# A change to a kernel

A Trainium2 kernel in Tile. Each change is traced through the code before it is run; then its result is given, and at the end why.

## The inputs

From the reference program:

~~~python
kernel_name = 'mk_decoder_postln_d2_seqx_r4_f333b7'
~~~

The reference program's inputs, by name, type and shape:

~~~text
x: float32 [4, 512, 512]
ctx_1024: float32 [4, 512, 256]
fside_BxSx2_0: float32 [4, 512, 2]
L0_attn_Wq: float32 [512, 512]
L0_attn_bq: float32 [512]
L0_attn_Wk: float32 [512, 512]
L0_attn_bk: float32 [512]
L0_attn_Wv: float32 [512, 512]
L0_attn_bv: float32 [512]
L0_attn_Wo: float32 [512, 512]
L0_attn_bo: float32 [512]
L0_xattn_Wq: float32 [128, 256]
L0_xattn_bq: float32 [128]
L0_xattn_Wk: float32 [128, 256]
L0_xattn_bk: float32 [128]
L0_ffn_down_w: float32 [512, 256]
L0_ffn_down_b: float32 [256]
L0_ffn_up_w: float32 [256, 512]
L0_ffn_up_b: float32 [512]
L0_ffn_router_w: float32 [512, 8]
L0_ffn_router_b: float32 [8]
L0_ffn_shared_w1: float32 [256, 256]
L0_ffn_shared_b1: float32 [256]
L0_ffn_shared_w2: float32 [256, 256]
L0_ffn_shared_b2: float32 [256]
L0_ffn_core_w: float32 [512, 512]
L0_ffn_core_b: float32 [512]
L0_ffn_e0_w1: float32 [256, 256]
L0_ffn_e0_b1: float32 [256]
L0_ffn_e0_w2: float32 [256, 256]
L0_ffn_e0_b2: float32 [256]
L0_ffn_e1_w1: float32 [256, 512]
L0_ffn_e1_b1: float32 [512]
L0_ffn_e1_w2: float32 [512, 256]
L0_ffn_e1_b2: float32 [256]
L0_ffn_e2_w1: float32 [256, 768]
L0_ffn_e2_b1: float32 [768]
L0_ffn_e2_w2: float32 [768, 256]
L0_ffn_e2_b2: float32 [256]
L0_ffn_e3_w1: float32 [256, 1024]
L0_ffn_e3_b1: float32 [1024]
L0_ffn_e3_w2: float32 [1024, 256]
L0_ffn_e3_b2: float32 [256]
L0_ffn_e4_w1: float32 [256, 256]
L0_ffn_e4_b1: float32 [256]
L0_ffn_e4_w2: float32 [256, 256]
L0_ffn_e4_b2: float32 [256]
L0_ffn_e5_w1: float32 [256, 512]
L0_ffn_e5_b1: float32 [512]
L0_ffn_e5_w2: float32 [512, 256]
L0_ffn_e5_b2: float32 [256]
L0_ffn_e6_w1: float32 [256, 768]
L0_ffn_e6_b1: float32 [768]
L0_ffn_e6_w2: float32 [768, 256]
L0_ffn_e6_b2: float32 [256]
L0_ffn_e7_w1: float32 [256, 1024]
L0_ffn_e7_b1: float32 [1024]
L0_ffn_e7_w2: float32 [1024, 256]
L0_ffn_e7_b2: float32 [256]
L1_attn_Wqkv: float32 [512, 3072]
L1_attn_Wo: float32 [2048, 512]
L1_xattn_Wq: float32 [512, 512]
L1_xattn_Wkv: float32 [256, 1024]
L1_xattn_Wout: float32 [512, 512]
L1_xattn_bout: float32 [512]
L1_ffn_w_gate: float32 [2048, 512]
L1_ffn_w_up: float32 [2048, 512]
L1_ffn_w_down: float32 [512, 2048]
~~~

## The kernel

This version passes the check below. Parts that the changes do not touch are left out, as marked.

~~~python
from contextlib import ExitStack
import numpy as np
import concourse.bass as bass
import concourse.tile as tile
from concourse import mybir
# ... lines 6 to 11 stand in the diff
PSUM = bass.MemoryType.PSUM
P = 128
B, S, F = 4, 512, 512
T = B * S
CTX = 256
L = 256
HID = [256, 512, 768, 1024, 256, 512, 768, 1024]
N_EXP = len(HID)
COST_LAMBDA = 1e-07
H1 = 16
D1 = 128
INNER = 2048
LN_EPS = 1e-05
Q_EPS = 1e-05
MASK_NEG = -2.3819763e38
ROUND = 12582912.0
TWO_PI_HI = 6.28125
TWO_PI_LO = float(np.float64(2 * np.pi) - 6.28125)
# ... lines 30 to 36 stand in the diff
R_BV, R_BO, R_CORE, R_UP, R_OUT = range(5)
def _constants():
    c = np.zeros((P, N_CONST), np.float32)
    r = np.arange(P)
    c[r, C_ID + r] = 1.0
    c[r ^ 1, C_PERM + r] = 1.0
    c[:, C_MASK:C_MASK + P] = np.where(r[None, :] > r[:, None], np.float32(MASK_NEG), np.float32(0.0))
    e = np.arange(N_EXP)
    c[:, C_LT:C_LT + 64] = (e[None, :] < e[:, None]).astype(np.float32).reshape(1, 64)
    c[:, C_COST:C_COST + 8] = np.float32(COST_LAMBDA) * np.array([2 * L * h for h in HID], np.float32)
    c[:, C_EVEN] = (r // 16) % 2 == 0
    c[:, C_ODD] = (r // 16) % 2 == 1
    c[:, C_ROW0] = r % 32 == 16
    c[:, C_ROW1] = r % 32 == 0
    c[:, C_SEL:C_SEL + P] = r[:, None] % 32 == r[None, :] % 16
    half = 4
    freqs = np.float32(10000.0) ** (-np.arange(half, dtype=np.float32) / np.float32(half))
    f = freqs[(r % 8) // 2]
    c[:, C_FC] = f
# ... lines 56 to 70 stand in the diff
    wp = ctx.enter_context(tc.tile_pool(name="weights", bufs=10))
    xp = ctx.enter_context(tc.tile_pool(name="resid", bufs=1))
    cp = ctx.enter_context(tc.tile_pool(name="const", bufs=1))
# ... lines 74 to 79 stand in the diff
        pools.clear()
        for name, (bufs, space) in space_of.items():
            kind = {"space": PSUM} if space else {}
            pools[name] = held.enter_context(tc.tile_pool(name=name, bufs=bufs, **kind))
    WIDE = {"pp": (1, False), "ps_s": (3, True), "ps_t": (2, True), "ps_m": (3, True)}
    ctx.callback(held.close)
    V, A, G, PE = nc.vector, nc.scalar, nc.gpsimd, nc.tensor
    def act(tag, free, bufs=1, dtype=F32):
        return ap.tile([P, *free], dtype, tag=tag, name=tag, bufs=bufs)
    def tmp(dtype=F32):
        return tp.tile([P, 512], dtype, tag="tmp", name="tmp")
    def small(n, tag, bufs=2):
        return sp.tile([P, n], F32, tag=tag, name=tag, bufs=bufs)
    def prob(tag, free, bufs, dtype=F32):
        return pools["pp"].tile([P, *free], dtype, tag=tag, name=tag, bufs=bufs)
    def pss():
        return pools["ps_s"].tile([P, 512], F32, tag="s", name="ps_s")
    def pst(dtype=F32):
        if "ps_t" not in pools:
            return psm(dtype)
        return pools["ps_t"].tile([P, 512], dtype, tag="t", name="ps_t")
    def psm(dtype=F32):
        return pools["ps_m"].tile([P, 512], dtype, tag="m", name="ps_m")
    def psb():
        return pools["ps_b"].tile([P, 2, 512], F32, tag="b", name="ps_b")
    def weight(free=(2048,), dtype=F32):
        return wp.tile([P, *free], dtype, tag="w", name="w")
    def load(src, free):
        w = weight(free)
        nc.sync.dma_start(w, src)
        return w
    def rows(w):
        return w.rearrange("(k p) n -> p k n", p=P)
    def tk(t):
        return slice(t * P, (t + 1) * P)
    def cols(b):
        return slice(b * S, (b + 1) * S)
    def mm(ps, lhs, rhs):
        n = len(lhs)
        for i, (x, y) in enumerate(zip(lhs, rhs)):
            PE.matmul(ps, lhsT=x, rhs=y, start=(i == 0), stop=(i == n - 1))
    kc = cp.tile([P, N_CONST], F32, tag="kc", name="kc")
    nc.sync.dma_start(kc, a["k_cols"])
    bc = cp.tile([P, N_COLS], F32, tag="bc", name="bc")
    nc.sync.dma_start(bc, a["b_cols"])
    pos_of = cp.tile([2 * B, P], F32, tag="pos_of", name="pos_of")
    nc.sync.dma_start(pos_of, a["k_pos"])
    ident = kc[:, C_ID:C_ID + P]
    perm = kc[:, C_PERM:C_PERM + P]
    causal_mask = kc[:, C_MASK:C_MASK + P]
    identb = cp.tile([P, P], BF16, tag="identb", name="identb")
    V.tensor_copy(identb, ident)
    ones = cp.tile([P, P], F32, tag="ones", name="ones")
    G.memset(ones, 1.0)
    def bias_row(i):
        t = ap.tile([P, 512], F32, tag="bias", name="bias", bufs=2)
        nc.sync.dma_start(t, a["b_rows"][i].partition_broadcast(P))
        return t
    def load_xt(b):
        xt = act("xT", [4, S])
        nc.sync.dma_start(xt, rows(a["xT"])[:, :, cols(b)])
        return xt
    xt0 = load_xt(0)
    w_q = load(rows(a["L0_attn_Wq"]), (4, F))
    w_k = load(rows(a["L0_attn_Wk"]), (4, F))
    w_v = load(rows(a["L0_attn_Wv"]), (4, F))
    bv = bias_row(R_BV)
    w_o = load(rows(a["L0_attn_Wo"]), (4, F))
    bo = bias_row(R_BO)
    X = []
    for t in range(T // P):
        x = xp.tile([P, F], F32, tag=f"x{t}", name=f"x{t}")
        nc.sync.dma_start(x, a["x"][tk(t), :])
        X.append(x)
    w_x0 = weight((2, 2, P))
    nc.sync.dma_start(w_x0[:, 0], rows(a["L0_xattn_WqT"]))
    nc.sync.dma_start(w_x0[:, 1], rows(a["L0_xattn_WkT"]))
    def layernorm(b):
        mv = small(8, "mv")
        for i in range(4):
            st = sp.tile([P, 6], F32, tag="bn", name="bn")
            V.bn_stats(st, X[4 * b + i])
            V.bn_aggr(mv[:, 2 * i:2 * i + 2], st)
        rstd = small(4, "rstd")
        A.activation(rstd, mv.rearrange("p (t s) -> p t s", s=2)[:, :, 1], AF.Sqrt, bias=LN_EPS)
        V.reciprocal(rstd, rstd)
        for i in range(4):
            x = X[4 * b + i]
            V.tensor_scalar(x, x, mv[:, 2 * i:2 * i + 1], rstd[:, i:i + 1], ALU.subtract, ALU.mult)
    def transposed(b):
        xt = act("xT", [4, S])
        for k in range(4):
            pt = pst()
            for t in range(4):
                PE.transpose(pt[:, tk(t)], X[4 * b + t][:, tk(k)], ident)
            if k % 2:
                V.tensor_copy(xt[:, k, :], pt)
            else:
                A.copy(xt[:, k, :], pt)
        return xt
    def softmax_scores(q, k, causal=False):
        ps, sums, nmax = [], small(4, "sums", 3), small(4, "nmax", 3)
# ... lines 182 to 193 left out
    def softmax_transposed(scored, causal=False):
        ps, sums = scored
# ... lines 196 to 200 left out
        for c in range(4):
            lo = c if causal else 0
            pt = pst()
# ... lines 204 to 212 left out
    def pipelined(heads, first, second):
        held = None
        for h in heads:
            got = first(h)
            if held is not None:
                second(*held)
            held = (h, got)
        second(*held)
    def add_projection(b, lhs, rhs):
        for t in range(4):
            ps = psm()
            mm(ps, [x[:, tk(t)] for x in lhs], rhs)
            V.tensor_tensor(X[4 * b + t], X[4 * b + t], ps, ALU.add)
    def chunks(w):
        return [w[:, k, :] for k in range(w.shape[1])]
    def l0_attn(xt0):
        open_pools({"pp": (1, False), "ps_s": (4, True), "ps_t": (2, True), "ps_m": (2, True)})
        scale = 1.0 / float(np.sqrt(8.0))
        pairs = [(b, m) for b in range(B) for m in range(4)]
        st, qk, acc, soft, turned = {"xt": xt0}, {}, {}, {}, {}
# ... lines 233 to 271 left out
        def normalise(n, qi):
            probs, sums, _ = soft[n]
# ... lines 274 to 277 left out
        def turn(n, qi, i):
            if (n, i) not in turned:
                turned[n, i] = prob(f"PT{i}", [4, S], 1)
            p, pt = soft[n][0][qi, i], pst()
            for c in range(4):
                PE.transpose(pt[:, tk(c)], p[:, tk(c)], ident)
            dst = turned[n, i][:, :, tk(qi)]
            src = pt.rearrange("p (c q) -> p c q", c=4)
            if i:
                A.copy(dst, src)
            else:
                V.tensor_copy(dst, src)
        def values(n):
# ... lines 291 to 294 left out
            for c in range(4):
                for i in range(2):
                    h = 2 * m + i
                    PE.matmul(av[half(i), :], lhsT=st["v"][:, c, 64 * h:64 * h + 64],
                              rhs=turned[n, i][:, c, :], start=(c == 0), stop=(c == 3))
            A.copy(st["ft"][:, m, :], av)
            del turned[n, 0], turned[n, 1], soft[n]
        N = len(pairs)
        for n in range(2):
            for step in range(4):
                project(n, step)
# ... lines 306 to 311 left out
        for n, (b, m) in enumerate(pairs):
            for step in range(4):
                turn(n, step, 0)
                if n + 1 < N:
                    scores(n + 1, step)
                turn(n, step, 1)
                if n + 2 < N:
                    project(n + 2, step)
                if n + 1 < N and step:
                    normalise(n + 1, step - 1)
            if m == 1 and b + 1 < B:
                st["xt"] = load_xt(b + 1)
            values(n)
            if n + 1 < N:
                normalise(n + 1, 3)
            if m == 3:
                if b + 1 < B:
                    prep_values(b + 1)
                add_projection(b, chunks(st["ft"]), chunks(w_o))
                layernorm(b)
    l0_attn(xt0)
    open_pools(WIDE)
    def load_ctx(b):
        c = prob("ctx", [2, S], 1)
        nc.sync.dma_start(c, rows(a["ctxT"])[:, :, cols(b)])
        return c
    def l0_xattn(b):
        c = load_ctx(b)
        q, k = prob("q", [S], 3), prob("k", [S], 3)
        ps = psm()
        mm(ps, chunks(w_x0[:, 0]), chunks(c))
        V.tensor_scalar(q, ps, bc[:, B_XQ:B_XQ + 1], None, ALU.add)
        ps = psm()
        mm(ps, chunks(w_x0[:, 1]), chunks(c))
        A.activation(k, ps, AF.Identity, bias=bc[:, B_XK:B_XK + 1])
        scored = softmax_scores(q, k)
        xt = transposed(b)
# ... lines 349 to 362 left out
        pos = ap.tile([2 * B, S], F32, tag="bias", name="pos", bufs=2)
        for b in range(B):
            nc.sync.dma_start(pos[2 * b:2 * b + 2, :], a["posT"][:, cols(b)])
        ps = psm()
        PE.matmul(ps, lhsT=pos_of, rhs=pos, start=True, stop=True)
        sine(turns[0], ps, kc[:, C_FC:C_FC + 1], float(np.pi / 2))
        sine(turns[1], ps, kc[:, C_FS:C_FS + 1], 0.0)
    def load_ffn0():
        core = load(rows(a["L0_ffn_core_w"]), (4, F))
# ... lines 372 to 374 left out
        nc.sync.dma_start(down, rows(a["L0_ffn_down_w"]))
        nc.sync.dma_start(up, rows(a["L0_ffn_up_w"]))
        rw = cp.tile([P, 4, N_EXP], F32, tag="rw", name="rw")
        nc.sync.dma_start(rw, rows(a["L0_ffn_router_w"]))
        rb = cp.tile([P, N_EXP], F32, tag="rb", name="rb")
        nc.sync.dma_start(rb, a["L0_ffn_router_b"].partition_broadcast(P))
        return core, down, up, rw, rb
    def load_expert(e):
        name = f"L0_ffn_e{e}" if e < N_EXP else "L0_ffn_shared"
        hid = HID[e] if e < N_EXP else L
        n1, n2 = 2 * hid, hid // P * L
        if n1 + n2 <= 2048:
            w = weight()
            w1, w2 = w[:, :n1], w[:, n1:n1 + n2]
        else:
            w1, w2 = weight()[:, :n1], weight()[:, :n2]
        w1 = w1.rearrange("p (k n) -> p k n", k=2)
        w2 = w2.rearrange("p (k n) -> p k n", n=L)
        nc.sync.dma_start(w1, rows(a[name + "_w1"]))
        nc.sync.dma_start(w2, rows(a[name + "_w2"]))
        return w1, w2
    core_w, down_w, up_w, rw, rb = load_ffn0()
    order = [N_EXP, *range(N_EXP)]
# ... lines 398 to 552 stand in the diff
            V.scalar_tensor_tensor(y[0:64], ps[64:128], scale, sin[64:128], ALU.mult, ALU.mult)
            V.scalar_tensor_tensor(y[64:128], ps[0:64], scale, sin[0:64], ALU.mult, ALU.mult)
            G.tensor_tensor(dst, x, y, ALU.add)
        heads = [(b, h) for b in range(B) for h in range(H1)]
        st, qs, ks, ps_q, ps_sm = {}, {}, {}, {}, {}
        def prep_values(b):
            v = prob("v", [4, F], 1)
            for t in range(4):
                ps = psm()
                mm(ps, [st["xt"][:, k, tk(t)] for k in range(4)], chunks(wv))
                A.copy(v[:, t, :], ps)
            st["v"] = v
        def keys(n):
            b, h = heads[n]
            if h % 4 == 0:
                ps = psm()
                mm(ps, [wk[:, k, tk(h // 4)] for k in range(4)], chunks(st["xt"]))
                ks[b, h // 4] = prob("k", [S], 3)
                rope(ks[b, h // 4], ps, 1.0)
# ... lines 572 to 593 left out
        def normalise(n, qi):
            probs, sums, _ = ps_sm[n]
# ... lines 596 to 598 left out
        def turn(n, c):
            probs = ps_sm[n][0]
            pt = pst()
            for qi in range(c, 4):
                PE.transpose(pt[:, tk(qi)], probs[qi][:, tk(c)], ident)
            sb = prob("PT", [S], 6)
            if c % 2:
                V.tensor_copy(sb[:, c * P:], pt[:, c * P:])
            else:
                A.copy(sb[:, c * P:], pt[:, c * P:])
            return sb
# ... lines 610 to 633 left out
        for n, (b, h) in enumerate(heads):
# ... lines 635 to 637 left out
            for i in range(4):
                qi = 3 - i
                if n + 1 < N:
                    scores(n + 1, qi)
                if n + 2 < N:
                    queries(n + 2, i)
                pts.append(turn(n, i))
                if n + 1 < N and i:
                    normalise(n + 1, qi + 1)
            values(n, pts)
            if n + 1 < N:
# ... lines 649 to 654 stand in the diff
                layernorm(b)
                if b + 1 < B:
                    prep_values(b + 1)
    quant = {}
    EARLY, MIDDLE, LATE = range(3)
    def quantized(plan, name, n, sums_at, rounds_at):
        src = rows(a[name])
        per = 2048 // n
        got = {}
        def chunk(c):
            got["w"] = load(src[:, per * c:per * (c + 1), :], (per, n))
        def half(w, i):
            return w.rearrange("p k n -> p (k n)")[:, 1024 * i:1024 * i + 1024]
        def add_up(c, i):
            if c == 0 and i == 0:
                got["part"] = small(8, "part", 1)
            V.tensor_reduce(got["part"][:, 2 * c + i:2 * c + i + 1], half(got["w"], i), AX.X, ALU.add,
                            apply_absolute_value=True)
        def scale_of():
            row = small(1, "one", 8)
            V.tensor_reduce(row, got["part"], AX.X, ALU.add)
            ps = pst()
            PE.matmul(ps[:, :1], lhsT=ones, rhs=row, start=True, stop=True)
            scale = cp.tile([P, 1], F32, tag=f"ws_{name}", name="ws")
            V.tensor_scalar(scale, ps[:, :1], 1.0 / (F * INNER), Q_EPS, ALU.mult, ALU.add)
            got["inv"] = cp.tile([P, 1], F32, tag=f"wi_{name}", name="wi")
            V.reciprocal(got["inv"], scale)
            wq = got["wq"] = [weight((2 * per, n), BF16) for _ in range(2)]
# ... lines 683 to 695 left out
    def l1_xattn():
        even, odd = kc[:, C_EVEN:C_EVEN + 1], kc[:, C_ODD:C_ODD + 1]
        mask = (even, odd)
        one_row = (kc[:, C_ROW0:C_ROW0 + 1], kc[:, C_ROW1:C_ROW1 + 1])
        st, qk, pts, avs, kept, vv, maxes = {}, {}, {}, {}, {}, [], []
        def strip(i):
            return slice(32 * i, 32 * i + 32)
        def load_batch(b):
            own = weight((4, S))
# ... lines 705 to 713 left out
        def turn_residual(b, k):
            if k == 0:
                st["xt"] = act("xT", [4, S])
            pt = psm()
# ... lines 718 to 739 left out
        def rotate(what):
            cos, sin = st["rope"]
# ... lines 742 to 758 left out
        def row_maxes(g, qi, half, s):
            at = maxes[g % 2][:, qi, :].rearrange("p (i c) -> p i c", c=32)
            V.tensor_reduce(at[:, 2 * half:2 * half + 2, 16 * (1 - g % 2)], s, AX.X, ALU.max, negate=True)
        def turn_maxes(g):
            pt, q = psm(), qk["q", g]
# ... lines 764 to 792 left out
        def invert_sums():
            pt = psm()
# ... lines 795 to 797 left out
            of = pt.rearrange("p (q i u c) -> p q i u c", q=4, u=2, c=16)
# ... lines 799 to 855 left out
        for name, n, steps in (("L1_ffn_gateT", INNER, (2, 19)), ("L1_ffn_upT", INNER, (35, 52)),
                               ("L1_ffn_downT", F, (68, 110))):
            quantized(plan, name, n, *steps)
        def begin(i):
# ... lines 860 to 874 left out
        def run():
# ... lines 876 to 883 left out
            N = 32 * B
            for step in range(min(x for x, _ in todo), max(x for x, _ in todo) + 1):
                ahead, now, past = step + 5, step, step - 1
                for half in range(2):
                    if 0 <= ahead < N:
                        s1 = psb()
                        first_pass(ahead // 4, ahead % 4, half, s1)
                    if 0 <= now < N:
                        s2 = psb()
                        second_pass(now // 4, now % 4, 1 - half, s2)
                    if 0 <= ahead < N:
                        row_maxes(ahead // 4, ahead % 4, half, s1)
                    if 0 <= now < N:
                        exponentials(now // 4, now % 4, 1 - half, s2)
                    if half == 0:
                        for f, args in todo.get((step, EARLY), ()):
                            f(*args)
                        if 0 <= past < N:
                            values(past // 4, past % 4)
                        for f, args in todo.get((step, MIDDLE), ()):
                            f(*args)
                for f, args in todo.get((step, LATE), ()):
# ... lines 906 to 912 stand in the diff
        wg, sg = quant["L1_ffn_gateT"]
        wu, su = quant["L1_ffn_upT"]
        wd, sd = quant["L1_ffn_downT"]
        def quantize(x, scratch, xq, s):
            V.tensor_reduce(s, x, AX.X, ALU.max, apply_absolute_value=True)
            V.tensor_scalar(s, s, 1.0 / 127.0, Q_EPS, ALU.mult, ALU.add)
            inv = small(1, "one", 8)
            V.reciprocal(inv, s)
            V.tensor_scalar(scratch, x, inv, ROUND, ALU.mult, ALU.add)
            A.activation(xq, scratch, AF.Copy, bias=-ROUND)
        def flipped(dst, src, n):
            for c in range(n // 4):
                pt = pst(BF16)
                for i in range(4):
                    PE.transpose(pt[:, tk(i)], src[:, tk(4 * c + i)], identb)
                V.tensor_copy(dst[:, 4 * c:4 * c + 4, :], pt.rearrange("p (k n) -> p k n", k=4))
        def first(t):
            s = small(1, "one", 8)
            xq, xqt = tmp(BF16), prob("q", [4, P], 3, BF16)
            quantize(X[t], tmp(), xq, s)
            flipped(xqt, xq, 4)
            gs, us = small(1, "one", 8), small(1, "one", 8)
            V.tensor_tensor(gs, s, sg, ALU.mult)
            V.tensor_tensor(us, s, su, ALU.mult)
            h = [prob("P", [512], 8) for _ in range(4)]
            for n in range(4):
                pg, pu = pss(), psm()
                nn = slice(512 * n, 512 * n + 512)
                mm(pg, chunks(xqt), [w[:, nn] for w in wg])
                mm(pu, chunks(xqt), [w[:, nn] for w in wu])
                g = tmp()
                A.activation(g, pg, AF.Silu, scale=gs)
                V.scalar_tensor_tensor(h[n], pu, us, g, ALU.mult, ALU.mult)
            return h
        def second(t, h):
            part, s, inv = small(4, "part4"), small(1, "one", 8), small(1, "one", 8)
            for n in range(4):
                V.tensor_reduce(part[:, n:n + 1], h[n], AX.X, ALU.max, apply_absolute_value=True)
            V.tensor_reduce(s, part, AX.X, ALU.max)
            V.tensor_scalar(s, s, 1.0 / 127.0, Q_EPS, ALU.mult, ALU.add)
            V.reciprocal(inv, s)
            hq = prob("v", [4, 512], 1, BF16)
            for n in range(4):
                V.tensor_scalar(h[n], h[n], inv, ROUND, ALU.mult, ALU.add)
                A.activation(hq[:, n, :], h[n], AF.Copy, bias=-ROUND)
            hqt = act("attnT", [16, P], dtype=BF16)
            flipped(hqt, hq.rearrange("p n c -> p (n c)"), 16)
            po = psm()
            mm(po, chunks(hqt), wd)
            ds = small(1, "one", 8)
            V.tensor_tensor(ds, s, sd, ALU.mult)
            V.scalar_tensor_tensor(X[t], po, ds, X[t], ALU.mult, ALU.add)
            if t % 4 == 3:
                layernorm(t // 4)
                for i in range(4):
                    nc.sync.dma_start(out[tk(t - 3 + i), :], X[t - 3 + i])
        pipelined(range(T // P), first, second)
    l1_ffn()
def _layout(inp):
    f = {k: np.asarray(v) for k, v in inp.items()}
    d = {"x": f["x"].reshape(T, F)}
    d["xT"] = d["x"].T
    d["ctxT"] = f["ctx_1024"].reshape(T, CTX).T
    d["posT"] = f["fside_BxSx2_0"].reshape(T, 2).T
    for n in ("Wq", "Wk", "Wv", "Wo"):
        d[f"L0_attn_{n}"] = f[f"L0_attn_{n}"]
    d["L0_xattn_WqT"], d["L0_xattn_WkT"] = f["L0_xattn_Wq"].T, f["L0_xattn_Wk"].T
    for n in ("down_w", "up_w", "router_w", "router_b", "shared_w1", "shared_w2", "core_w"):
        d[f"L0_ffn_{n}"] = f[f"L0_ffn_{n}"]
    for e in range(N_EXP):
        for n in ("w1", "w2"):
            d[f"L0_ffn_e{e}_{n}"] = f[f"L0_ffn_e{e}_{n}"]
    for n in ("L1_attn_Wqkv", "L1_attn_Wo", "L1_xattn_Wq", "L1_xattn_Wkv", "L1_xattn_Wout"):
        d[n] = f[n]
    for n in ("gate", "up", "down"):
        d[f"L1_ffn_{n}T"] = f[f"L1_ffn_w_{n}"].T
    along = [f["L0_attn_bq"], f["L0_attn_bk"], f["L0_xattn_bq"], f["L0_xattn_bk"], f["L0_ffn_down_b"]]
    along += [f[f"L0_ffn_e{e}_b1"] for e in range(N_EXP)] + [f["L0_ffn_shared_b1"]]
# ... lines 991 to 996 stand in the diff
def build(arrays):
    import concourse.bacc as bacc
    nc = bacc.Bacc("TRN2", target_bir_lowering=False, num_devices=1)
    args = {k: nc.dram_tensor(f"in_{k}", v.shape, mybir.dt.from_np(v.dtype), kind="ExternalInput").ap()
            for k, v in arrays.items()}
    out = nc.dram_tensor("out_0", (T, F), F32, kind="ExternalOutput").ap()
    with tile.TileContext(nc) as tc:
        decoder_kernel(tc, args, out)
    return nc
def kernel(**inputs):
# ... lines 1007 to 1010 left out
    return r.results[0]["out_0"].reshape(B, S, F)
~~~

## The check

Each version is built for the chip and then run in the instruction-level simulator with its race detector on. The run must end, and the outputs must be finite and agree with the reference within bounds. A version can fail by a data race, a semaphore race, a deadlock, NaN or inf, wrong values, a read of memory that it has not written, or a refusal by the build. The simulator fills memory that was never written with NaN and refuses most reads of bytes that still belong to an earlier tile. Tile gives a tile its slot at its first write; tiles of one tag take their slots in the order in which the code first writes them, while other ready work may be reordered; a deadlock over slots is found when the kernel is built.

## Change 1, to the kernel above

~~~diff
--- before.py
+++ after.py
@@ -6,6 +6,7 @@
 from concourse._compat import with_exitstack
 F32 = mybir.dt.float32
 BF16 = mybir.dt.bfloat16
+I32 = mybir.dt.int32
 AF = mybir.ActivationFunctionType
 ALU = mybir.AluOpType
 AX = mybir.AxisListType
@@ -30,7 +31,9 @@
 PI_IN = 3.1415925
 C_ID, C_PERM, C_MASK, C_LT, C_COST, C_EVEN, C_ODD, C_FC, C_FS, C_B2W, C_ROW0, C_ROW1, C_SEL = (
     0, 128, 256, 384, 448, 456, 457, 458, 459, 460, 461, 462, 463)
-N_CONST = 591
+C_BELOW, C_BASE = 591, 719
+N_CONST = 727
+ROOM, BLOCK, MORE = T, 512, 384
 B_Q, B_K, B_XQ, B_XK, B_DOWN, B_E1 = 0, 4, 8, 9, 10, 12
 N_HCH = sum(HID) // P
 N_COLS = B_E1 + N_HCH + L // P
@@ -56,15 +59,15 @@
     c[:, C_FS] = np.where(r % 2 == 0, -f, f)
     c[:N_EXP, C_B2W] = 1.0
     c[N_EXP, C_B2W] = 0.1
-    sel8 = np.zeros((N_EXP, N_EXP, P), np.float32)
-    sel8[e, e, :] = 1.0
+    c[:, C_BELOW:C_BELOW + P] = r[:, None] < r[None, :]
+    c[:, C_BASE:C_BASE + N_EXP] = e * ROOM
     pos_of = np.zeros((2 * B, P), np.float32)
     pos_of[2 * (r // 32) + (r % 16) // 8, r] = 1.0
     fr = np.float32(1.0) / np.float32(10000.0) ** (np.arange(0, D1, 2, dtype=np.float32) / np.float32(D1))
     ang = np.arange(S, dtype=np.float32)[None, :] * fr[:, None]
     cos, sin = np.cos(ang), np.sin(ang)
     rope = np.stack([np.concatenate([cos, cos]), np.concatenate([sin, -sin])]).astype(np.float32)
-    return {"k_cols": c, "k_sel8": sel8.reshape(N_EXP, N_EXP * P), "k_pos": pos_of, "k_rope": rope}
+    return {"k_cols": c, "k_pos": pos_of, "k_rope": rope}
 @with_exitstack
 def decoder_kernel(ctx: ExitStack, tc: tile.TileContext, a: dict, out: bass.AP):
     nc = tc.nc
@@ -74,6 +77,7 @@
     ap = ctx.enter_context(tc.tile_pool(name="act", bufs=1))
     tp = ctx.enter_context(tc.tile_pool(name="tmp", bufs=4))
     sp = ctx.enter_context(tc.tile_pool(name="small", bufs=2))
+    dp = ctx.enter_context(tc.tile_pool(name="lists", bufs=1, space=bass.MemoryType.DRAM))
     pools, held = {}, ExitStack()
     def open_pools(space_of):
         held.close()
@@ -398,155 +402,303 @@
     experts = {e: load_expert(e) for e in order[:2]}
     for b in range(B):
         l0_xattn(b)
-    def gates(b, xt, gt):
+    def l0_ffn():
+        hidden_of = dp.tile([N_EXP * ROOM, L], F32, tag="hidden", name="hidden")
+        result_of = dp.tile([N_EXP * ROOM, L], F32, tag="result", name="result")
+        slots = [cp.tile([P, T // P], I32, tag=f"slot{k}", name="slot") for k in range(2)]
+        share = [cp.tile([P, T // P], F32, tag=f"share{k}", name="share") for k in range(2)]
+        run = cp.tile([P, N_EXP], F32, tag="run", name="run")
+        counts = cp.tile([P, 12], I32, tag="counts", name="counts")
+        cub, ub = bias_row(R_CORE), bias_row(R_UP)
+        b_down = prob("ctx", [2, S], 1).rearrange("p k n -> p (k n)")[:, :L]
+        nc.sync.dma_start(b_down, a["b_down"].partition_broadcast(P))
+        G.tensor_tensor(cub, cub, ub, ALU.add)
+        G.memset(run, 0.0)
+        b1g = cp.tile([P, N_HCH], F32, tag="b1g", name="b1g")
+        A.activation(b1g, bc[:, B_E1:B_E1 + N_HCH], AF.Gelu)
+        gh, shared = [weight(), weight()], [weight(), weight()]
+        base = {e: B_E1 + sum(HID[:e]) // P for e in range(N_EXP + 1)}
+        st, rt, scatters, now = {}, {}, [], {}
         def t48(m):
             return sp.tile([P, 4, N_EXP], F32, tag=f"t48_{m}", name="t48", bufs=1)
         def along(x):
             return x.unsqueeze(2).to_broadcast([P, 4, N_EXP])
-        ps = psm()
-        lg = t48(0)
-        for t in range(4):
-            mm(ps[:, 8 * t:8 * t + 8], [xt[:, k, tk(t)] for k in range(4)], chunks(rw))
-        V.tensor_tensor(lg, ps[:, :32].rearrange("p (t e) -> p t e", t=4),
-                        rb.unsqueeze(1).to_broadcast([P, 4, N_EXP]), ALU.add)
-        V.tensor_tensor(lg, lg, kc[:, C_COST:C_COST + 8].unsqueeze(1).to_broadcast([P, 4, N_EXP]),
-                        ALU.subtract)
-        mx, sm = small(4, "mx", 1), small(4, "sm", 1)
-        V.tensor_reduce(mx, lg, AX.X, ALU.max)
-        V.tensor_tensor(lg, lg, along(mx), ALU.subtract)
-        A.activation(lg, lg, AF.Exp)
-        V.tensor_reduce(sm, lg, AX.X, ALU.add)
-        V.reciprocal(sm, sm)
-        p = t48(1)
-        V.tensor_tensor(p, lg, along(sm), ALU.mult)
-        above, ties = (tmp()[:, :256].rearrange("p (t e j) -> p t e j", t=4, e=8) for _ in range(2))
-        pj = p.unsqueeze(2).to_broadcast([P, 4, 8, 8])
-        pe = p.unsqueeze(3).to_broadcast([P, 4, 8, 8])
-        lower = kc[:, C_LT:C_LT + 64].rearrange("p (e j) -> p e j", e=8)
-        V.tensor_tensor(ties, pj, pe, ALU.is_equal)
-        V.tensor_tensor(ties, ties, lower.unsqueeze(1).to_broadcast([P, 4, 8, 8]), ALU.mult)
-        V.tensor_tensor(above, pj, pe, ALU.is_gt)
-        V.tensor_tensor(above, above, ties, ALU.add)
-        rank, first, second = t48(2), t48(3), t48(4)
-        V.tensor_reduce(rank, above, AX.X, ALU.add)
-        V.tensor_scalar(first, rank, 0.0, None, ALU.is_equal)
-        V.tensor_scalar(second, rank, 1.0, None, ALU.is_equal)
-        p1, p2 = small(4, "p1", 1), small(4, "p2", 1)
-        V.tensor_tensor(lg, first, p, ALU.mult)
-        V.tensor_reduce(p1, lg, AX.X, ALU.add)
-        V.tensor_tensor(lg, second, p, ALU.mult)
-        V.tensor_reduce(p2, lg, AX.X, ALU.add)
-        e2, g1 = small(4, "e2", 1), small(4, "g1", 1)
-        V.tensor_tensor(e2, p2, p1, ALU.subtract)
-        A.activation(e2, e2, AF.Exp)
-        V.tensor_scalar(g1, e2, 1.0, None, ALU.add)
-        V.reciprocal(g1, g1)
-        V.tensor_tensor(e2, e2, g1, ALU.mult)
-        V.tensor_tensor(first, first, along(g1), ALU.mult)
-        V.tensor_tensor(second, second, along(e2), ALU.mult)
-        V.tensor_tensor(first, first, second, ALU.add)
-        pt = pst()
-        for t in range(4):
-            PE.transpose(pt[:N_EXP, tk(t)], first[:, t, :], ident)
-        V.tensor_copy(gt[:, cols(b)], pt[:N_EXP, :])
-    def l0_ffn():
-        cub, ub = bias_row(R_CORE), bias_row(R_UP)
-        G.tensor_tensor(cub, cub, ub, ALU.add)
-        b1g = cp.tile([P, N_HCH], F32, tag="b1g", name="b1g")
-        A.activation(b1g, bc[:, B_E1:B_E1 + N_HCH], AF.Gelu)
-        gh = [weight(), weight()]
-        acc = [weight(), weight()]
-        gt = pools["pp"].tile([N_EXP, T], F32, tag="v", name="gt", bufs=1)
-        for b in range(B):
-            xt = transposed(b)
+        def rows_of(i):
+            return gh[i // 8][:, L * (i % 8):L * (i % 8) + L]
+        def hidden(b):
+            xt = st["xt"] = transposed(b)
+            for t in (0, 2):
+                ps = psm()
+                for u in range(2):
+                    mm(ps[:, L * u:L * u + L], [xt[:, k, tk(t + u)] for k in range(4)], chunks(down_w))
+                i = 4 * b + t
+                g = gh[i // 8][:, L * (i % 8):L * (i % 8) + 2 * L]
+                V.tensor_tensor(g.rearrange("p (u n) -> p u n", u=2), ps.rearrange("p (u n) -> p u n", u=2),
+                                b_down.unsqueeze(1).to_broadcast([P, 2, L]), ALU.add)
+                A.activation(g, g, AF.Gelu)
+            gx = st["gx", b] = prob("v", [4, S], 1) if b == 2 else act("attnT", [4, S])
+            A.activation(gx, xt, AF.Gelu)
+        def logits(b):
+            ps, lg, xt = psm(), t48(0), st["xt"]
+            for t in range(4):
+                mm(ps[:, 8 * t:8 * t + 8], [xt[:, k, tk(t)] for k in range(4)], chunks(rw))
+            V.tensor_tensor(lg, ps[:, :32].rearrange("p (t e) -> p t e", t=4),
+                            rb.unsqueeze(1).to_broadcast([P, 4, N_EXP]), ALU.add)
+            V.tensor_tensor(lg, lg, kc[:, C_COST:C_COST + 8].unsqueeze(1).to_broadcast([P, 4, N_EXP]),
+                            ALU.subtract)
+            mx, sm = small(4, "mx", 1), small(4, "sm", 1)
+            V.tensor_reduce(mx, lg, AX.X, ALU.max)
+            V.tensor_tensor(lg, lg, along(mx), ALU.subtract)
+            A.activation(lg, lg, AF.Exp)
+            V.tensor_reduce(sm, lg, AX.X, ALU.add)
+            V.reciprocal(sm, sm)
+            p = t48(1)
+            V.tensor_tensor(p, lg, along(sm), ALU.mult)
+            above, ties = (tmp()[:, :256].rearrange("p (t e j) -> p t e j", t=4, e=8) for _ in range(2))
+            pj = p.unsqueeze(2).to_broadcast([P, 4, 8, 8])
+            pe = p.unsqueeze(3).to_broadcast([P, 4, 8, 8])
+            lower = kc[:, C_LT:C_LT + 64].rearrange("p (e j) -> p e j", e=8)
+            V.tensor_tensor(ties, pj, pe, ALU.is_equal)
+            V.tensor_tensor(ties, ties, lower.unsqueeze(1).to_broadcast([P, 4, 8, 8]), ALU.mult)
+            V.tensor_tensor(above, pj, pe, ALU.is_gt)
+            V.tensor_tensor(above, above, ties, ALU.add)
+            rank, first, second = t48(2), t48(3), t48(4)
+            V.tensor_reduce(rank, above, AX.X, ALU.add)
+            V.tensor_scalar(first, rank, 0.0, None, ALU.is_equal)
+            V.tensor_scalar(second, rank, 1.0, None, ALU.is_equal)
+            both, before = t48(5), t48(6)
+            V.tensor_tensor(both, first, second, ALU.add)
+            V.tensor_copy(before[:, 0, :], run)
+            for t in range(3):
+                V.tensor_tensor(before[:, t + 1, :], before[:, t, :], both[:, t, :], ALU.add)
+            V.tensor_tensor(run, before[:, 3, :], both[:, 3, :], ALU.add)
+            rt[b] = first, second, both, before
+            p1, p2 = small(4, "p1", 1), small(4, "p2", 1)
+            V.tensor_tensor(lg, first, p, ALU.mult)
+            V.tensor_reduce(p1, lg, AX.X, ALU.add)
+            V.tensor_tensor(lg, second, p, ALU.mult)
+            V.tensor_reduce(p2, lg, AX.X, ALU.add)
+            g1, e2 = (x[:, 4 * b:4 * b + 4] for x in share)
+            V.tensor_tensor(e2, p2, p1, ALU.subtract)
+            A.activation(e2, e2, AF.Exp)
+            V.tensor_scalar(g1, e2, 1.0, None, ALU.add)
+            V.reciprocal(g1, g1)
+            V.tensor_tensor(e2, e2, g1, ALU.mult)
+        def send(b):
+            first, second, both, before = rt.pop(b)
+            ps, place = pst(), t48(0)
+            flat = [x.rearrange("p t e -> p (t e)") for x in (both, before)]
+            mm(ps[:, :32], [kc[:, C_BELOW:C_BELOW + P], ones], flat)
+            V.tensor_tensor(place, ps[:, :32].rearrange("p (t e) -> p t e", t=4),
+                            kc[:, C_BASE:C_BASE + 8].unsqueeze(1).to_broadcast([P, 4, N_EXP]), ALU.add)
+            for mask, slot in zip((first, second), slots):
+                at = small(4, "at")
+                V.tensor_tensor(mask, mask, place, ALU.mult)
+                V.tensor_reduce(at, mask, AX.X, ALU.add)
+                V.tensor_copy(slot[:, 4 * b:4 * b + 4], at)
+            for i in range(4 * b, 4 * b + 4):
+                for slot in slots:
+                    s = G.indirect_dma_start(out=hidden_of[:], out_offset=bass.IndirectOffsetOnAxis(
+                        ap=slot[:, i:i + 1], axis=0), in_=rows_of(i), in_offset=None).ins
+                    for other in scatters:
+                        tc.declare_no_dep(s, other, reason="every token has rows of its own")
+                    scatters.append(s)
+            if b == B - 1:
+                ps = pst()
+                PE.matmul(ps[:, :N_EXP], lhsT=ones, rhs=run, start=True, stop=True)
+                each = counts.rearrange("p (n c) -> p n c", c=3)
+                pairs = ps[:, :N_EXP].rearrange("p (n c) -> p n c", c=2)
+                most = small(4, "most", 1)
+                V.tensor_reduce(most, pairs, AX.X, ALU.max)
+                V.tensor_copy(each[:, :, 0], most)
+                V.tensor_copy(each[:, :, 1:3], pairs)
+        def core(b):
+            add_projection(b, chunks(st.pop(("gx", b))), chunks(core_w))
+        def products(e, n, x, col, sink):
+            w1, w2 = experts[e]
+            nj = w2.shape[1]
+            def first(j):
+                c = base[e] + j
+                ps = psm()
+                mm(ps[:, :n], [w1[:, k, tk(j)] for k in range(2)], x)
+                h, hg = prob("q", [S], 3), prob("k", [S], 3)
+                A.activation(h[:, :n], ps[:, :n], AF.Gelu, bias=bc[:, c:c + 1])
+                if e < N_EXP:
+                    V.tensor_scalar(hg[:, :n], h[:, :n], b1g[:, c - B_E1:c - B_E1 + 1], None, ALU.subtract)
+                else:
+                    V.tensor_scalar(hg, h, 0.1, None, ALU.mult)
+                return hg
+            def second(j, hg):
+                if j == 0:
+                    now["o"] = [pss(), pss()]
+                if e < N_EXP:
+                    for t in range(n // P):
+                        PE.matmul(now["o"][t // 2][:, L * (t % 2):L * (t % 2) + L], lhsT=hg[:, tk(t)],
+                                  rhs=w2[:, j, :], start=(j == 0), stop=(j == nj - 1))
+                else:
+                    for m in range(2):
+                        PE.matmul(now["o"][m], lhsT=w2[:, j, tk(m)], rhs=hg, start=(j == 0), stop=(j == nj - 1))
+                if j == nj - 1:
+                    sink(now["o"])
+            return [(lambda j=j: first(j), lambda hg, j=j: second(j, hg)) for j in range(nj)]
+        def run_pieces(pieces, between=()):
+            held, between = None, dict(between)
+            for i, (first, second) in enumerate(pieces):
+                got = first()
+                if i in between:
+                    between[i]()
+                if held:
+                    held[0](held[1])
+                held = second, got
+            held[0](held[1])
+        def shared_expert(b):
+            x = [prob("PT", [S], 6) for _ in range(2)]
             for m in range(2):
-                ps = psm()
-                mm(ps, [down_w[:, k, tk(m)] for k in range(4)], chunks(xt))
-                A.activation(gh[m][:, cols(b)], ps, AF.Gelu, bias=bc[:, B_DOWN + m:B_DOWN + m + 1])
-            gates(b, xt, gt)
-            gx = act("attnT", [4, S])
-            A.activation(gx, xt, AF.Gelu)
-            for t in range(4):
-                G.tensor_tensor(X[4 * b + t], X[4 * b + t], cub, ALU.add)
-            add_projection(b, chunks(gx), chunks(core_w))
-        sel8 = ap.tile([N_EXP, N_EXP, P], F32, tag="attnT", name="sel8")
-        nc.sync.dma_start(sel8, a["k_sel8"].rearrange("k (e p) -> k e p", e=N_EXP))
+                pt = pst()
+                for t in range(4):
+                    PE.transpose(pt[:, tk(t)], rows_of(4 * b + t)[:, tk(m)], ident)
+                V.tensor_copy(x[m], pt)
+            def sink(o):
+                A.copy(shared[0][:, cols(b)], o[0])
+                V.tensor_copy(shared[1][:, cols(b)], o[1])
+            run_pieces(products(N_EXP, S, x, None, sink))
+        def fetch(e, start, n, got=None):
+            got = got if got is not None else prob("ctx", [n // P, L], 1)
+            at = e * ROOM + start
+            d = nc.sync.dma_start(got, hidden_of[at:at + n, :].rearrange("(u p) n -> p u n", p=P)).ins
+            for s in scatters:
+                tc.add_manual_dep(d, s.name, mybir.DependencyInfo(
+                    mybir.DependencyClass.Sync, mybir.DependencyReason.DATA), reason="rows of the list")
+            return got
+        def turn(got, n, x=None):
+            x = x or [prob("PT", [S], 6) for _ in range(2)]
+            for m in range(2):
+                pt = pst()
+                for t in range(n // P):
+                    PE.transpose(pt[:, tk(t)], got[:, t, tk(m)], ident)
+                if m:
+                    V.tensor_copy(x[m][:, :n], pt[:, :n])
+                else:
+                    A.copy(x[m][:, :n], pt[:, :n])
+            return x
+        def store(e, start, n):
+            def sink(o):
+                for i in range((n // P + 1) // 2):
+                    u = min(2, n // P - 2 * i)
+                    r, w = prob("P", [S], 8), L * u
+                    if i:
+                        V.tensor_copy(r[:, :w], o[i][:, :w])
+                    else:
+                        A.copy(r[:, :w], o[i][:, :w])
+                    at = e * ROOM + start + 2 * i * P
+                    nc.sync.dma_start(result_of[at:at + u * P, :].rearrange("(u p) n -> p u n", p=P),
+                                      r[:, :w].rearrange("p (u n) -> p u n", u=u))
+            return sink
+        def block(e, start, n, x, between=()):
+            run_pieces(products(e, n, [y[:, :n] for y in x], None, store(e, start, n)), between)
+        def add_every(e):
+            w2 = experts[e][1]
+            ps, at = pst(), base[e] - B_E1
+            mm(ps[:1, :L], [b1g[:, at + i:at + i + 1] for i in range(w2.shape[1])], chunks(w2))
+            V.tensor_tensor(every, every, ps[:1, :L], ALU.add)
+        hidden(0)
+        logits(0)
+        core(0)
+        hidden(1)
+        send(0)
+        logits(1)
+        shared_expert(0)
+        hidden(2)
+        send(1)
+        logits(2)
+        core(1)
+        shared_expert(1)
+        hidden(3)
+        send(2)
+        logits(3)
         b2 = ap.tile([N_EXP + 1, L], F32, tag="bias", name="b2", bufs=2)
         nc.sync.dma_start(b2, a["b2_rows"])
-        every = pools["pp"].tile([1, L], F32, tag="every", name="every", bufs=1)
+        every = prob("cos", [S], 1)[:1, :L]
         ps = pst()
         PE.matmul(ps[:1, :L], lhsT=kc[:N_EXP + 1, C_B2W:C_B2W + 1], rhs=b2, start=True, stop=True)
         V.tensor_copy(every, ps[:1, :L])
-        steps = [(n, e, b, j) for n, e in enumerate(order) for b in range(B)
-                 for j in range((HID[e] if e < N_EXP else L) // P)]
-        base = {e: B_E1 + sum(HID[:e]) // P for e in range(N_EXP + 1)}
-        now = {}
-        def first(step):
-            n, e, b, j = step
-            if b == 0 and j == 0 and n + 1 < len(order) and order[n + 1] not in experts:
-                experts[order[n + 1]] = load_expert(order[n + 1])
-            w1, w2 = experts[e]
-            nj = w2.shape[1]
-            if e < N_EXP and b == 0 and j == 0:
-                ps = pst()
-                mm(ps[:1, :L], [b1g[:, base[e] - B_E1 + i:base[e] - B_E1 + i + 1] for i in range(nj)],
-                   chunks(w2))
-                V.tensor_tensor(every, every, ps[:1, :L], ALU.add)
-            if e < N_EXP and j == 0:
-                ps = pst()
-                PE.matmul(ps, lhsT=sel8[:, e, :], rhs=gt[:, cols(b)], start=True, stop=True)
-                now["g"] = tmp()
-                A.copy(now["g"], ps)
-            ps = psm()
-            mm(ps, [w1[:, k, tk(j)] for k in range(2)], [g[:, cols(b)] for g in gh])
-            h = prob("q", [S], 3)
-            c = base[e] + j
-            A.activation(h, ps, AF.Gelu, bias=bc[:, c:c + 1])
-            hg = prob("k", [S], 3)
-            if e < N_EXP:
-                V.scalar_tensor_tensor(hg, h, b1g[:, c - B_E1:c - B_E1 + 1], now["g"],
-                                       ALU.subtract, ALU.mult)
-            else:
-                V.tensor_scalar(hg, h, 0.1, None, ALU.mult)
-            return hg
-        def second(step, hg):
-            n, e, b, j = step
-            _, w2 = experts[e]
-            nj = w2.shape[1]
-            if j == 0:
-                now["o"] = [pss(), pss()]
-            for m in range(2):
-                PE.matmul(now["o"][m], lhsT=w2[:, j, tk(m)], rhs=hg, start=(j == 0), stop=(j == nj - 1))
-            if j == nj - 1:
-                for m in range(2):
-                    o = acc[m][:, cols(b)]
-                    if n == 0:
-                        V.tensor_copy(o, now["o"][m])
-                    else:
-                        V.tensor_tensor(o, o, now["o"][m], ALU.add)
+        shared_expert(2)
+        send(3)
         all_angles()
-        pipelined(steps, first, second)
+        experts.update((e, load_expert(e)) for e in range(1, 4))
+        shared_expert(3)
+        add_every(0)
+        add_every(1)
+        def add_bias():
+            for x in X:
+                G.tensor_tensor(x, x, cub, ALU.add)
+        turned = {0: turn(fetch(0, 0, BLOCK), BLOCK)}
+        add_bias()
+        for e in range(N_EXP):
+            ahead = {}
+            if e + 1 < N_EXP:
+                got = fetch(e + 1, 0, BLOCK)
+                ahead[1] = lambda: turned.update({e + 1: turn(got, BLOCK)})
+            block(e, 0, BLOCK, turned.pop(e), ahead)
+            if 0 < e < N_EXP - 1:
+                add_every(e + 1)
+            if e % 2 == 0:
+                continue
+            got = act("xT", [2, MORE // P, L])
+            more = [fetch(e - 1 + i, BLOCK, MORE, got[:, i]) for i in range(2)]
+            most, *count = nc.values_load_multi_w_load_instructions(counts[0:1, 3 * (e // 2):3 * (e // 2) + 3])[1]
+            with tc.If(most > BLOCK):
+                for i in range(2):
+                    with tc.If(count[i] > BLOCK):
+                        x = turn(more[i], MORE)
+                        block(e - 1 + i, BLOCK, MORE, x)
+                        with tc.If(count[i] > BLOCK + MORE):
+                            for start in range(BLOCK + MORE, ROOM, MORE):
+                                n = min(MORE, ROOM - start)
+                                block(e - 1 + i, start, n, turn(fetch(e - 1 + i, start, n), n, x))
+            experts.update((i, load_expert(i)) for i in range(e + 3, min(e + 5, N_EXP)))
         everyT = cp.tile([P, 2], F32, tag="everyT", name="everyT")
         for m in range(2):
             ps = pst()
             PE.matmul(ps[:, :1], lhsT=every[:, tk(m)], rhs=ones[:1, :1], start=True, stop=True)
             V.tensor_copy(everyT[:, m:m + 1], ps[:, :1])
+        results = {}
         for b in range(B):
-            o = act("xT", [2, S])
+            y = results[b] = weight((4, 2, L))
+            for t in range(4):
+                for k in range(2):
+                    G.indirect_dma_start(out=y[:, t, k, :], out_offset=None, in_=result_of[:],
+                                         in_offset=bass.IndirectOffsetOnAxis(
+                                             ap=slots[k][:, 4 * b + t:4 * b + t + 1], axis=0))
+        core(2)
+        core(3)
+        def finish(b):
+            y, o = results.pop(b), prob("ctx", [2, S], 1)
+            for t in range(4):
+                g1, g2 = (x[:, 4 * b + t:4 * b + t + 1] for x in share)
+                A.activation(y[:, t, 0, :], y[:, t, 0, :], AF.Copy, scale=g1)
+                V.scalar_tensor_tensor(y[:, t, 0, :], y[:, t, 1, :], g2, y[:, t, 0, :], ALU.mult, ALU.add)
             for m in range(2):
-                V.tensor_scalar(o[:, m, :], acc[m][:, cols(b)], everyT[:, m:m + 1], None, ALU.add)
+                pt = pst()
+                for t in range(4):
+                    PE.transpose(pt[:, tk(t)], y[:, t, 0, tk(m)], ident)
+                V.scalar_tensor_tensor(o[:, m, :], pt, everyT[:, m:m + 1], shared[m][:, cols(b)],
+                                       ALU.add, ALU.add)
             add_projection(b, chunks(o), chunks(up_w))
             layernorm(b)
-    l0_ffn()
-    def l1_attn(at_end):
+        return finish
+    finish = l0_ffn()
+    def l1_attn(at_start, at_end):
+        cos, sin = prob("cos", [S], 1), prob("sin", [S], 1)
+        nc.sync.dma_start(cos, a["k_rope"][0])
+        nc.sync.dma_start(sin, a["k_rope"][1])
         wqkv = rows(a["L1_attn_Wqkv"])
         wk = load(wqkv[:, :, 4 * F:5 * F], (4, F))
         wv = load(wqkv[:, :, 5 * F:6 * F], (4, F))
-        wq = [load(wqkv[:, :, g * F:(g + 1) * F], (4, F)) for g in range(4)]
-        wo = [load(rows(a["L1_attn_Wo"])[:, 4 * g:4 * g + 4, :], (4, F)) for g in range(4)]
-        cos, sin = prob("cos", [S], 1), prob("sin", [S], 1)
-        nc.sync.dma_start(cos, a["k_rope"][0])
-        nc.sync.dma_start(sin, a["k_rope"][1])
+        wq, wo = [None] * 4, [None] * 4
+        for of, g in ((wq, 0), (wq, 1), (wo, 0), (wq, 2), (wo, 1), (wq, 3), (wo, 2), (wo, 3)):
+            src = wqkv[:, :, g * F:(g + 1) * F] if of is wq else rows(a["L1_attn_Wo"])[:, 4 * g:4 * g + 4, :]
+            of[g] = load(src, (4, F))
         def rope(dst, ps, scale):
             x, y = tmp(), tmp()
             V.scalar_tensor_tensor(x, ps, scale, cos, ALU.mult, ALU.mult)
@@ -649,6 +801,8 @@
                 normalise(n + 1, 0)
             if h == 13 and b + 1 < B:
                 st["xt"] = transposed(b + 1)
+            if n < 3:
+                at_start(n)
             if n >= N - 5:
                 at_end(n - N + 5)
             if h == 15:
@@ -906,7 +1060,8 @@
                     f(*args)
         return begin, run
     begin, run = l1_xattn()
-    l1_attn(begin)
+    finish(0)
+    l1_attn(lambda n: finish(n + 1), begin)
     run()
     open_pools(WIDE)
     def l1_ffn():
@@ -991,6 +1146,7 @@
     d["b_cols"] = np.concatenate(along).reshape(N_COLS, P).T
     d["b_rows"] = np.stack([f[n] for n in ("L0_attn_bv", "L0_attn_bo", "L0_ffn_core_b", "L0_ffn_up_b",
                                            "L1_xattn_bout")])
+    d["b_down"] = f["L0_ffn_down_b"]
     d["b2_rows"] = np.stack([f[f"L0_ffn_e{e}_b2"] for e in range(N_EXP)] + [f["L0_ffn_shared_b2"]])
     d.update(_constants())
     return {k: np.ascontiguousarray(v) for k, v in d.items()}
~~~

### Trace

**Step 1, the hunks.**
- I32 is added, as are C_BELOW=591, C_BASE=719, N_CONST=727, and ROOM=2048, BLOCK=512, MORE=384.
- `k_sel8` goes; a strict "below" matrix and list bases e*2048 come in.
- A DRAM pool `lists` holds `hidden_of` and `result_of`, each [16384, 256] F32.
- `gates` and the dense expert loop become routing with lists: `logits`, `send` (indirect scatter), `fetch`, `turn`, `products`, `store`, two levels of `tc.If`, and a gather into `results`.
- Tags touched include w (10 slots), ctx, v, attnT, xT, PT, P, q, k, cos, t48_0 to t48_6. PSUM pools: s, t, m.
- `l1_attn` gets `at_start`, a new load order, and `cos`/`sin` loaded first. `finish(0)` runs before it.
- `_layout` gains `b_down`.

**Step 2, constants.** C_SEL=463 plus 128 is 591, C_BELOW ends at 719, and C_BASE ends at 727 = N_CONST. `b_down` is [256], broadcast over partitions into [P, L]. Nothing printed still reads `k_sel8`. These agree.

**Step 3, list places.** `before[:, t+1, :]` adds up this partition's earlier marks. `mm(ps[:, :32], [C_BELOW, ones], flat)` adds marks on lower partitions of the same tile to the marks of earlier tiles on all partitions. For token (t, p) that is its index in the list, without duplicates. `mask * place`, reduced over e, gives e*2048+index, at most 16383, exact in F32. Each row has one writer, so `declare_no_dep` among the scatters is justified. `run` is seeded by `G.memset(run, 0.0)`.

**Step 4, routing tiles with one slot.** `rt[b]` holds t48_3 to t48_6 from `logits(b)` to `send(b)`. The code order is logits(0), send(0), logits(1), send(1), logits(2), send(2), logits(3), send(3). Each `rt` is popped before the next is written, and `place = t48(0)` follows the last use of `lg`. No cycle.

**Step 5, gx.** b=0 takes attnT, and core(0) precedes hidden(1). b=1 takes attnT again, and core(1) precedes hidden(3). b=2 takes v, and b=3 takes attnT until core(3). Each one-slot tag is free at its next first write.

**Step 6, weight slots.** Could the ten slots lock? Experts 1, 2, 3 need 1+2+2. The lines for `down` and `up` are left out; the widths (1024+1024) would fit one slot, but that is not shown. On that reading core, down/up, shared expert, e0, gh×2 and shared×2 hold eight. Two loads go at once, and the rest wait for `gh` and the shared expert, which end by `shared_expert(3)`; that function needs no later load. Ten are then held. e=1 loads experts 4 and 5 (two slots) after 0 and 1; e=3 loads 6 and 7 (four) after 2 and 3. In `l1_attn`, down/up, shared×2 and results 1 to 3 hold six, so wk, wv, wq0, wq1 fit, and wo0 waits for `finish(1)` at n=0. Whether a left-out line reads wo earlier is not visible; the load order suggests not.

**Step 7, ordering of lists.** `fetch` adds a Sync dependency on every scatter in `scatters`, and the first fetch follows send(3), so all 32 are present. The gathers read `result_of[:]`, overlapping every store; Tile tracks that read after write. No unordered pair shows.

**Step 8, what does a fetch read?** `fetch(0, 0, BLOCK)` reads `hidden_of[0:512, :]`, a full 512 rows, whatever the count. Only scatters write `hidden_of`, one row per (token, choice): 2048*2 = 4096 rows over eight lists, a mean of 512. All eight lists reach 512 only if every one is exactly 512. Further, `more = [fetch(e - 1 + i, BLOCK, MORE, ...)]` runs before the `tc.If` and reads rows 512 to 895 of each list unconditionally. For all those rows to be written, each list would need 896, or 7168 in total. So rows never written are read on every input. No memset of either DRAM tile is printed, and the simulator holds NaN there.

**Step 9, does the NaN stay in its row?** In `products` tokens are columns of `x`, so `w1` products keep them apart. `hg[:, tk(t)]` is lhsT, so output rows are per token, and the gather reads only real places. The weak link is `turn`: `PE.transpose(pt[:, tk(t)], got[:, t, tk(m)], ident)`. The Trainium skill (TensorE: Matmul & The Clock Gate) describes it as a MATMUL with data and identity, `out = in.T @ identity`. The contraction runs over the 128 tokens of the tile. As arithmetic, a NaN token times a zero of the identity is NaN, which spreads to all tokens of that tile. A list of count 480, for example, has its tile t=3 partly filled: 96 real tokens are mixed with 32 NaN rows. As arithmetic, if transposition moves values untouched, the NaN stays in columns 480 to 511, still passes through Gelu, matmuls and copies, and is stored in unused rows of `result_of`. Under the first reading, NaN that got as far as the transpose would reach the output through the gather.

**Step 10, PSUM groups in `second`.** For e < N_EXP the loop at j=0 issues t=0 into columns 0:256 of `now["o"][0]` with start, then t=1 into columns 256:512 of the same bank with start. The page on PSUM says `first_mm` clears written bits over the whole 2 KiB bank on the quadrants written. After t=1, columns 0:256 have clear bits. At j=1, t=0 has start=False, finds clear bits and overwrites: the j=0 product is lost. t=1 keeps its sum. Every expert has nj ≥ 2 (256/128), so tiles t=0 and t=2 of each full block lose hidden chunk 0. On a chip that is finite but wrong, on every schedule. By contrast, `hidden` and `logits` finish one group before the next starts in the bank, so nothing is lost there.

**Step 11, remaining places.** `counts` is written for column 0 and columns 1:3 of each group, so `counts[0:1, 3*(e//2):...]` reads written words. `between` index 1 exists since nj ≥ 2. PT holds at most turned[e+1] (2), the present x (2) and the branch's x, within six. `every` uses tag cos and ends before `l1_attn` claims it. `G.indirect_dma_start` and `G.tensor_tensor` touch no PSUM.

**Step 12, weighing.** Two faults stand. The bank sharing of step 10 gives wrong values on a chip with certainty. The unwritten list rows of steps 8 and 9 are read earlier, also on every input; if their NaN got as far as the transpose and it acts as a product with the identity, NaN would swamp real tokens and hide the wrong sums. Met first is the NaN. If the simulator's transposition is a pure move and NaN off the outputs is tolerated, the fault of step 10 remains. The forecast is a failure, with NaN the likeliest first sign and wrong values second.

Verdict before the run: it produces NaN or inf (chance of passing: 5 in 100).

### Result

The version produced NaN or inf.

~~~text
NonfiniteError: hidden_3073 has 12288 nan elements, 9.375%
~~~

## Trying a fix

Step 8 found this. 12288 at 9.375% gives 131072 elements, one 512-row `fetch` of `hidden_of`; 48 rows were never scattered. Both lists need finite rows before use, with every scatter ordered behind the fill. Step 10's bank clearing lies behind it and needs one start per bank.

~~~diff
--- before.py
+++ after.py
@@ -418,4 +418,10 @@
         A.activation(b1g, bc[:, B_E1:B_E1 + N_HCH], AF.Gelu)
         gh, shared = [weight(), weight()], [weight(), weight()]
+        G.memset(gh[1], 0.0)
+        blank, fills = gh[1].rearrange("p (u n) -> p u n", n=L), []
+        for at in range(0, N_EXP * ROOM, 8 * P):
+            fills.append(nc.sync.dma_start(
+                hidden_of[at:at + 8 * P, :].rearrange("(u p) n -> p u n", p=P), blank).ins)
+            nc.sync.dma_start(result_of[at:at + 8 * P, :].rearrange("(u p) n -> p u n", p=P), blank)
         base = {e: B_E1 + sum(HID[:e]) // P for e in range(N_EXP + 1)}
         st, rt, scatters, now = {}, {}, [], {}
@@ -501,4 +507,7 @@
                     s = G.indirect_dma_start(out=hidden_of[:], out_offset=bass.IndirectOffsetOnAxis(
                         ap=slot[:, i:i + 1], axis=0), in_=rows_of(i), in_offset=None).ins
+                    for d in fills:
+                        tc.add_manual_dep(s, d.name, mybir.DependencyInfo(
+                            mybir.DependencyClass.Sync, mybir.DependencyReason.DATA), reason="zeros of the list")
                     for other in scatters:
                         tc.declare_no_dep(s, other, reason="every token has rows of its own")
@@ -535,5 +544,6 @@
                     for t in range(n // P):
                         PE.matmul(now["o"][t // 2][:, L * (t % 2):L * (t % 2) + L], lhsT=hg[:, tk(t)],
-                                  rhs=w2[:, j, :], start=(j == 0), stop=(j == nj - 1))
+                                  rhs=w2[:, j, :], start=(j == 0 and t % 2 == 0),
+                                  stop=(j == nj - 1 and (t % 2 == 1 or t == n // P - 1)))
                 else:
                     for m in range(2):
~~~

Every row of both lists is zero before a scatter, store or gather, so short lists give finite padding. `gh[1]` lends its space until `hidden(2)` rewrites it, adding no weight slot. The even tile clears the bank once and the odd tile then overwrites clear bits. The risks are the 16 added waits per scatter, the simulator's view of a group spanning two tiles, and faults in the conditional blocks that the NaN hid. Chance of passing: 66 in 100.

The patched version passed the check.

The run confirms that the three hunks together pass; none was run alone, and the patched version was not run on a chip. It cures the fault. "Both lists need finite rows" is too wide: the gathers pick rows that `store` wrote, so no run shows a need to fill `result_of`. "16 added waits" are 16 declared dependencies. `hidden(2)` now waits for all 32 fills from `gh[1]`.

## Why change 1 failed

A fixed block may be read only where every one of its rows has been written, whatever the counts. The rule comes from the check, where memory never written holds NaN. Before the change no list existed: each expert read `gh`, which all tokens had filled.

On a chip the rows would hold whatever HBM held. Finite leftovers stay in unused rows. NaN or inf bits could spread if the transpose acts as the product `in.T @ identity`, as the Trainium skill (TensorE: Matmul & The Clock Gate) writes it, so harm from this fault is unclear (not run).

The trace in hindsight. Step 8 decided it: a fixed 512-row read over lists filled only by count. One count in step 1 is false: the `tc.If` blocks nest three deep (`most > BLOCK`, `count[i] > BLOCK`, `count[i] > BLOCK + MORE`), not two; nothing in the verdict rests on it. The totals of step 8 hold: 4096 entries, mean 512, 7168 needed for 896 each.

Step 9's branch on how NaN moves through the transpose stays open: the report names the list itself, so the run likely stopped at the fetch. Step 10's PSUM fault is not what the message reports, and no run isolated it; by the Trainium skill (PSUM — Partial Sum Buffer) it is real. The patched version lacks it, starting only where `t % 2 == 0`. Step 6 rested on a left-out line for `down` and `up`.

To carry over. When dense work becomes lists filled by scatter and read back in fixed blocks, compare the rows each read covers with the rows written; if a count can fall short, look for the line that fills the rest first.
